# A change to a kernel

A Trainium2 kernel in Tile for eight cores. Each change is traced through the code before it is run; then its result is given, and at the end why.

## The inputs

From the reference program:

~~~python
kernel_name = 'mk_adj_resnorm_d2_adj_r2_95c6bc'
_drawn_inputs = setup_float32
def setup_float32(seed: int=0):
    np.random.seed(seed)
    _w = jnp.asarray
    def _rec_inputs():
        import jax
        import jax.numpy as jnp
        _gk = jax.random.key(0)
        x = -0.0002928 + 1 * jax.random.normal(jax.random.fold_in(_gk, 1), (2048, 512), jnp.float32)
        _a = jax.random.bernoulli(jax.random.fold_in(_gk, 2), 0.00390625, (2048, 2048))
        _a = jnp.logical_or(_a, jnp.swapaxes(_a, -1, -2))
        _a = jnp.logical_or(_a, jnp.eye(2048, dtype=bool))
        _af = _a.astype(jnp.float32)
        adj = _af
        return (x, adj)
    x, adj = _rec_inputs()
    def _L0_gnn_setup():
        import jax, jax.numpy as jnp
        import numpy as np
        N = 2048
        D_IN = 512
        H = 16
        DH = D_IN // H
        ALPHA = 0.2
        MASK_VAL = -65500.0
        key = jax.random.key(0)
        ks = jax.random.split(key, 7)
        x = jax.random.normal(ks[0], (N, D_IN), dtype=jnp.float32)
        adj = jax.random.randint(ks[1], (N, N), 0, 2).astype(jnp.float32)
        s = 1.0 / np.sqrt(D_IN)
        W_seq = jax.random.normal(ks[2], (D_IN, D_IN), dtype=jnp.float32) * s
        a1 = jax.random.normal(ks[3], (DH,), dtype=jnp.float32) / np.sqrt(DH)
        a2 = jax.random.normal(ks[4], (DH,), dtype=jnp.float32) / np.sqrt(DH)
        W_out = jax.random.normal(ks[5], (D_IN, D_IN), dtype=jnp.float32) * s
        b_out = jax.random.normal(ks[6], (D_IN,), dtype=jnp.float32) * 0.01
        return {'x': x, 'adj': adj, 'W_seq': W_seq, 'a1': a1, 'a2': a2, 'W_out': W_out, 'b_out': b_out}
    _L0_gnn_all = _L0_gnn_setup()
    _L0_gnn_in = {k: v for k, v in _L0_gnn_all.items() if k in ('W_seq', 'a1', 'a2', 'W_out', 'b_out')}
    del _L0_gnn_all
    def _L1_gnn_setup():
        import jax, jax.numpy as jnp
        import numpy as np
        N = 4096
        D = 512
        def adjacent_mat(adj):
            adj = adj + jnp.eye(adj.shape[0], dtype=adj.dtype)
            deg = jnp.sum(adj, axis=1)
            dinv = jnp.where(deg > 0, deg ** (-0.5), 0.0).astype(adj.dtype)
            return dinv[:, None] * adj * dinv[None, :]
        key = jax.random.key(0)
        k1, k2 = jax.random.split(key)
        x = jax.random.normal(k1, (N, D), dtype=jnp.float32)
        Coefficient2 = 1e-08 * jnp.ones((N, N), dtype=jnp.float32)
        A = jax.random.uniform(k2, (N, N), dtype=jnp.float32)
        return {'x': x, 'Coefficient2': Coefficient2, 'A': A}
    _L1_gnn_all = _L1_gnn_setup()
    _L1_gnn_in = {k: v for k, v in _L1_gnn_all.items() if k in ()}
    del _L1_gnn_all
    return {'x': x, 'adj': adj, 'L0_gnn_W_seq': _L0_gnn_in['W_seq'], 'L0_gnn_a1': _L0_gnn_in['a1'], 'L0_gnn_a2': _L0_gnn_in['a2'], 'L0_gnn_W_out': _L0_gnn_in['W_out'], 'L0_gnn_b_out': _L0_gnn_in['b_out']}
def setup_float32(seed=0):
    import zlib
    import numpy as np
    out = dict(_drawn_inputs(seed))
    spreads = {}
    factors = {}
    for name, (base, spread) in spreads.items():
        noise = np.random.default_rng([zlib.crc32(name.encode()), seed]).standard_normal(out[name].shape)
        drawn = base * np.exp(spread * noise) if base else spread * noise
        out[name] = jnp.asarray(drawn.astype(out[name].dtype))
    for name, factor in factors.items():
        out[name] = (out[name] * factor).astype(out[name].dtype)
    return out
def setup_inputs():
    return {k: jnp.asarray(v).astype(jnp.bfloat16) for k, v in setup_float32(0).items()}
~~~

## The kernel

This version passes the check below.

~~~python
from concourse import mybir
import concourse.bass as bass
from concourse.masks import make_identity
A = mybir.AluOpType
AF = mybir.ActivationFunctionType
BF = mybir.dt.bfloat16
F32 = mybir.dt.float32
AX = mybir.AxisListType
N, D, H, DH = 2048, 512, 16, 32
NI = 256
CLAMP = 40.0
LIMIT = 40.0
VW = H * (DH + 1)
VS = VW + 2
VR = VS + 2 * H
PATTERN = ("CBAA", "CBDB")
BIG = 2.0 ** 100
def input_shard_spec():
    return {"x": (("core_a", "core_b", "hbm"), None)}
def kernel(tc, ins, outs):
    nc = tc.nc
    x, adj, W, a1, a2, Wo, bo = (ins[k] for k in (
        "x", "adj", "L0_gnn_W_seq", "L0_gnn_a1", "L0_gnn_a2", "L0_gnn_W_out", "L0_gnn_b_out"))
    out = outs[0]
    with (
        tc.sbuf_pool(name="const", bufs=1) as cp,
        tc.sbuf_pool(name="big", bufs=1) as bp,
        tc.sbuf_pool(name="work", bufs=2) as wp,
        tc.sbuf_pool(name="relu", bufs=3) as rp,
        tc.sbuf_pool(name="R", bufs=6) as Rp,
        tc.sbuf_pool(name="exact", bufs=1) as xp,
        tc.psum_pool(name="pu", bufs=6) as pu,
        tc.psum_pool(name="pacc", bufs=1) as pacc,
    ):
        pm = pu
        Wt = bp.tile([128, 4, 512], BF, name="Wt")
        ab = cp.tile([128, 2, DH], BF, name="ab")
        nc.scalar.dma_start(out=ab[:, 0, :], in_=a1[:].partition_broadcast(128))
        nc.scalar.dma_start(out=ab[:, 1, :], in_=a2[:].partition_broadcast(128))
        nc.sync.dma_start(out=Wt[:], in_=W[:, :].rearrange("(t p) f -> p t f", p=128))
        xI = bp.tile([128, 2, 512], BF, name="xI")
        nc.sync.dma_start(out=xI[:], in_=x[:, :].rearrange("(t p) f -> p t f", p=128))
        pid = nc.sync.partition_id()
        arow = bp.tile([128, 2, N], BF, name="arow")
        for t in range(2):
            nc.sync.dma_start(out=arow[:, t, :], in_=adj[bass.ds(pid * NI + t * 128, 128), :])
        U16 = mybir.dt.uint16
        GT = bp.tile([128, 8, NI], BF, name="GT")
        V = bp.tile([128, 2, 8, VR], U16, name="V")
        Z = bp.tile([128, 2, 8, 512], BF, name="Z")
        Y = bp.tile([128, 2, 8, 512], BF, name="Y")
        O = bp.tile([128, 2, 8, 512], BF, name="O")
        ET = mybir.EngineType
        ENGS = {ET.PE, ET.DVE, ET.Activation, ET.Pool}
        with tc.collective(replica_groups=[list(range(8))], shared_outs=[GT[:], V[:], Z[:], Y[:], O[:]], sems=9) as cc:
            sm = cc.sems
            adjT = bp.tile([128, 16, NI], BF, name="adjT")
            warms = []
            SumT = bp.tile([128, 16, NI], BF, name="SumT")
            acl = bp.tile([128, 16, NI], BF, name="acl")
            def warm(n, out=None, rhs=None):
                if out is None:
                    warms.append(pm.tile([128, 512], F32, tag="m", name=f"warm{len(warms)}"))
                    out = warms[-1][:]
                if rhs is None:
                    rhs = zeros[:, 0:out.shape[1]]
                for _ in range(n):
                    nc.tensor.matmul(out, lhsT=zeros[:, 0:128], rhs=rhs, start=True, stop=True)
            def adj_block(t, tt, eng):
                pt = pm.tile([128, 8, 128], BF, tag="m", name=f"at{t}{tt}")
                for c in range(8):
                    nc.tensor.transpose(pt[:, c, :], arow[:, t, (2 * c + tt) * 128:(2 * c + tt + 1) * 128], ident[:])
                dst = adjT[:].rearrange("p (c two) i -> p two c i", two=2)[:, tt, :, t * 128:(t + 1) * 128]
                return eng(dst, pt[:])
            def sums(j4):
                d = nc.vector.tensor_tensor(out=SumT[:, 4 * j4:4 * j4 + 4, :], in0=acl[:, 4 * j4:4 * j4 + 4, :], in1=adjT[:, 4 * j4:4 * j4 + 4, :], op=A.add)
                tc.add_manual_dep(d.ins, last_mask.ins.name, mybir.DependencyInfo(mybir.DependencyClass.Sync, mybir.DependencyReason.DATA), reason="after the attention")
            sched = tc.manual_schedule(engines=ENGS)
            sched.__enter__()
            Wa = cp.tile([128, 4, 2, 128], BF, name="Wa")
            zeros = cp.tile([128, 512], BF, name="zeros")
            nc.vector.memset(zeros[:], 0.0)
            warm(7)
            nc.vector.memset(Wa[:], 0.0)
            ident = cp.tile([128, 128], BF, name="ident")
            make_identity(nc, ident[:])
            ones_bf = cp.tile([128, 128], BF, name="ones_bf")
            nc.vector.memset(ones_bf[:], 1.0)
            mhalf = cp.tile([128, 2], F32, name="mhalf")
            nc.vector.memset(mhalf[:], -0.5)
            degs = cp.tile([128, 2, 2], F32, name="degs")
            nc.vector.memset(degs[:], 1.0)
            Wl = cp.tile([128, 4, 2, H], BF, name="Wl")
            ohs = cp.tile([128, DH], F32, name="ohs")
            nc.vector.tensor_reduce(out=ohs[:], in_=ident[:].rearrange("p (r c) -> p c r", r=4), axis=AX.X, op=A.add)
            neg4 = cp.tile([128, 1], F32, name="neg4")
            nc.vector.tensor_scalar(out=neg4[:], in0=ohs[:, 4:5], scalar1=-1.0, scalar2=None, op0=A.mult)
            nc.vector.memset(neg4[32:64, :], 0.0)
            ohq = cp.tile([128, 4], F32, name="ohq")
            nc.vector.tensor_reduce(out=ohq[:], in_=ident[:].rearrange("p (q c) -> p q c", q=4), axis=AX.X, op=A.add)
            acol = cp.tile([128, 2], F32, name="acol")
            apr = cp.tile([128, 2, DH], F32, name="apr")
            nc.vector.tensor_tensor(out=apr[:], in0=ab[:], in1=ohs[:].unsqueeze(1).to_broadcast([128, 2, DH]), op=A.mult)
            nc.vector.tensor_reduce(out=acol[:], in_=apr[:], axis=AX.X, op=A.add)
            blk = cp.tile([128, 2, 4], BF, name="blk")
            for a in range(2):
                nc.vector.tensor_scalar(out=blk[:, a, :], in0=ohq[:], scalar1=acol[:, a:a + 1], scalar2=None, op0=A.mult)
            WT = bp.tile([128, 4, 512], BF, name="WT")
            for f in range(4):
                pt = pm.tile([128, 512], BF, tag="m", name=f"WTp{f}")
                for k in range(4):
                    nc.tensor.transpose(pt[:, k * 128:(k + 1) * 128], Wt[:, k, f * 128:(f + 1) * 128], ident[:])
                (nc.scalar.copy if f % 2 else nc.vector.tensor_copy)(WT[:, f, :], pt[:])
            xT = bp.tile([128, 4, NI], BF, name="xT")
            for kk in range(2):
                pt = pm.tile([128, 2, 256], BF, tag="m", name=f"xTp{kk}")
                for k in range(2):
                    for t in range(2):
                        nc.tensor.transpose(pt[:, k, t * 128:(t + 1) * 128], xI[:, t, (2 * kk + k) * 128:(2 * kk + k + 1) * 128], ident[:])
                (nc.scalar.copy if kk else nc.vector.tensor_copy)(xT[:, 2 * kk:2 * kk + 2, :], pt[:])
            wa = pm.tile([128, 4, 4, 2, 4], F32, tag="m", name="wa")
            for k in range(4):
                for f in range(4):
                    nc.tensor.matmul(wa[:, k, f].rearrange("p a q -> p (a q)"), lhsT=WT[:, f, k * 128:(k + 1) * 128],
                                     rhs=blk[:].rearrange("p a q -> p (a q)"), start=True, stop=True)
            Wh = Wa[:].rearrange("p k a (r c) -> p k a r c", c=32)[:, :, :, :, 0:4]
            nc.vector.tensor_copy(Wh[:, :, 1], wa[:, :, :, 1, :])
            nc.scalar.copy(Wh[:, :, 0], wa[:, :, :, 0, :])
            for a in (1, 0):
                nc.vector.tensor_tensor(out=Wl[:, :, a, :].rearrange("p k (r q) -> p k r q", q=4), in0=wa[:, :, :, a, :], in1=Wh[:, :, a], op=A.subtract)
            Vown = bp.tile([128, 2, VR], U16, name="Vown")
            nc.gpsimd.memset(Vown[:, :, VW:VS].bitcast(BF), 1.0)
            s1 = cp.tile([128, 2, H], F32, name="s1")
            s2c = cp.tile([128, 2, H], F32, name="s2c")
            Fih = cp.tile([128, 2, H], F32, name="Fih")
            GTown = bp.tile([128, NI], BF, name="GTown")
            CT = bp.tile([128, NI], BF, name="CT")
            def padded(a, dst):
                pt = pm.tile([128, NI], F32, tag="m", name=f"pad{a}")
                for k in range(4):
                    nc.tensor.matmul(pt[:], lhsT=Wa[:, k, a, :], rhs=xT[:, k, :], start=(k == 0), stop=(k == 3))
                nc.scalar.activation(dst, pt[:], AF.Exp, scale=0.8)
            def scores(a):
                scp = pm.tile([128, 2, H], F32, tag="m", name=f"scp{a}")
                for t in range(2):
                    o = scp[:, t, :]
                    for k in range(4):
                        lhsT = xT[:, k, t * 128:(t + 1) * 128]
                        nc.tensor.matmul(o.rearrange("p (r q) -> p r q", q=4), lhsT=lhsT,
                                         rhs=Wa[:, k, a, :].rearrange("p (r c) -> p r c", c=32)[:, :, 0:4], start=(k == 0), stop=False)
                        nc.tensor.matmul(o, lhsT=lhsT, rhs=Wl[:, k, a, :], start=False, stop=(k == 3))
                return scp
            def seq(t):
                ps = pm.tile([128, 512], F32, tag="m", name=f"seq{t}")
                for k in range(4):
                    nc.tensor.matmul(ps[:], lhsT=xT[:, k, t * 128:(t + 1) * 128], rhs=Wt[:, k, :], start=(k == 0), stop=(k == 3))
                Vh = Vown[:, t, 0:VW].bitcast(BF).rearrange("p (h d) -> p h d", h=H)
                nc.scalar.copy(Vh[:, :, DH], Fih[:, t, :])
                nc.vector.tensor_tensor(out=Vh[:, :, 0:DH], in0=ps[:].rearrange("p (h d) -> p h d", h=H),
                                        in1=Fih[:, t, :].unsqueeze(2).to_broadcast([128, H, DH]), op=A.mult)
                cc.remote_dma_broadcast_einops(V[:, t], Vown[:, t], remote_sem=sm[1 + t], repeat="R p f -> S p R f")
            off_edge = bp.tile([128, 2, 2, 4, 128], BF, name="off_edge")
            for t in range(2):
                for tt in range(2):
                    nc.gpsimd.tensor_scalar(out=off_edge[:, t, tt], in0=arow[:, t, :].rearrange("p (c two tt i) -> p c two tt i", two=2, tt=2, i=128)[:, :, 1, tt, :],
                                            scalar1=BIG, scalar2=-BIG, op0=A.mult, op1=A.add)
            padded(1, GTown[:])
            cc.remote_dma_broadcast_einops(GT[:], GTown[:], remote_sem=sm[0], repeat="R p f -> S p R f")
            s2p = scores(1)
            nc.vector.tensor_scalar(out=s2c[:], in0=s2p[:], scalar1=CLAMP, scalar2=-CLAMP, op0=A.min, op1=A.max)
            nc.scalar.activation(Fih[:], s2c[:], AF.Exp, scale=0.2)
            nc.vector.tensor_copy(Vown[:, :, VS:].bitcast(F32), s2p[:])
            padded(0, CT[:])
            seq(0)
            rhsA = bp.tile([128, 4, NI], BF, name="rhsA")
            for q in range(4):
                nc.vector.tensor_scalar(out=rhsA[:, q, :], in0=CT[:], scalar1=ohs[:, q:q + 1], scalar2=neg4[:], op0=A.mult, op1=A.add)
            adj_block(0, 0, nc.scalar.copy)
            seq(1)
            adj_block(0, 1, nc.vector.tensor_copy)
            s1p = scores(0)
            nc.scalar.copy(s1[:], s1p[:])
            cc.wait_inc(sm[0], 16, acquire=[GT[:]])
            for t in range(2):
                cc.wait_inc(sm[1 + t], 16, acquire=[V[:, t]])
            Wot = bp.tile([128, 4, 512], BF, name="Wot")
            brow = cp.tile([1, 512], BF, name="brow")
            x1 = bp.tile([128, 2, 512], F32, name="x1")
            zown = bp.tile([128, 2, 512], BF, name="zown")
            dz = bp.tile([128, 2, 512], F32, name="dz")
            yown = bp.tile([128, 2, 512], BF, name="yown")
            oown = bp.tile([128, 2, 512], BF, name="oown")
            def layernorm(dst, src):
                st = wp.tile([128, 6], F32, tag="st")
                nc.vector.bn_stats(out=st[:], in_=src)
                mv = wp.tile([128, 2], F32, tag="mv")
                nc.vector.bn_aggr(out=mv[:], in_=st[:])
                rs = wp.tile([128, 1], F32, tag="rs")
                nc.vector.tensor_scalar(out=rs[:], in0=mv[:, 1:2], scalar1=1e-5, scalar2=None, op0=A.add)
                nc.gpsimd.tensor_tensor(out=rs[:], in0=rs[:], in1=mhalf[:, 0:1], op=A.pow)
                nc.vector.tensor_scalar(out=dst, in0=src, scalar1=mv[:, 0:1], scalar2=rs[:], op0=A.subtract, op1=A.mult)
            steps = [(t, j) for t in range(2) for j in range(16)]
            accs, Rs, rls, banks = {}, {}, {}, {}
            hns = {}
            def vh(tt, c, h):
                return V[:, tt, c, 0:VW].bitcast(BF)[:, h * 33:h * 33 + 33]
            def rank(s):
                t, j = steps[s]
                tt, c = divmod(j, 8)
                kinds = PATTERN[s % len(PATTERN)]
                banks[s] = [pu.tile([128, 512], F32, tag="m", name=f"u{s}_{r}") for r in range(4)]
                for r in range(4):
                    nc.tensor.matmul(banks[s][r][:].rearrange("p (q i) -> p q i", q=4),
                                     lhsT=GT[32 * r:32 * r + 32, c, tt * 128:(tt + 1) * 128],
                                     rhs=rhsA[32 * r:32 * r + 32, :, t * 128:(t + 1) * 128], start=True, stop=(kinds[r] != "D"))
                for r in range(4):
                    if kinds[r] == "D":
                        nc.tensor.matmul(banks[s][r][:].rearrange("p (q i) -> p q i", q=4), lhsT=off_edge[:, t, tt, c // 2, :],
                                         rhs=ident[:].unsqueeze(1).to_broadcast([128, 4, 128]), start=False, stop=True)
            def mask_of(s):
                t, j = steps[s]
                tt, c = divmod(j, 8)
                return adjT[:, 2 * c + tt, t * 128:(t + 1) * 128]
            def mask4(s, n=4):
                return mask_of(s).unsqueeze(1).to_broadcast([128, n, 128])
            def slot(s, r):
                tiles = Rs[s]
                return tiles[r][:] if r < 2 else tiles[2][:, 4 * (r - 2):4 * (r - 2) + 4, :]
            def weights(s):
                kinds = PATTERN[s % len(PATTERN)]
                Rs[s] = [Rp.tile([128, 4, 128], BF, tag="R0", name=f"R{s}_0"), Rp.tile([128, 4, 128], BF, tag="R1", name=f"R{s}_1"),
                         Rp.tile([128, 8, 128], BF, tag="R2", name=f"R{s}_2")]
                r0 = rp.tile([128, 4, 128], BF, tag="r0", name=f"rl{s}_0")
                r2 = rp.tile([128, 8, 128], BF, tag="r2", name=f"rl{s}_2")
                rls[s] = [r0[:], None, r2[:, 0:4, :], r2[:, 4:8, :], r2]
                for r in range(4):
                    uv = banks[s][r][:].rearrange("p (q i) -> p q i", q=4)
                    if kinds[r] == "B":
                        nc.vector.scalar_tensor_tensor(out=slot(s, r), in0=uv, scalar=1.0 if r == 1 else 0.0, in1=mask4(s), op0=A.max, op1=A.mult)
                    else:
                        nc.scalar.activation(slot(s, r) if kinds[r] == "D" else rls[s][r], uv, AF.Relu)
                        if kinds[r] == "C":
                            nc.gpsimd.tensor_tensor(out=slot(s, r), in0=rls[s][r], in1=mask4(s), op=A.mult)
            def masks(s):
                kinds = PATTERN[s % len(PATTERN)]
                if kinds[2:] == "AA":
                    return nc.vector.tensor_tensor(out=Rs[s][2][:], in0=rls[s][4][:], in1=mask4(s, 8), op=A.mult)
                for r in range(4):
                    if kinds[r] == "A":
                        nc.vector.tensor_tensor(out=slot(s, r), in0=rls[s][r], in1=mask4(s), op=A.mult)
            def new_acc(t):
                if t not in accs:
                    accs[t] = pacc.tile([128, 2, 512], F32, tag="acc", name=f"acc{t}")
                return accs[t]
            def attend(s):
                t, j = steps[s]
                tt, c = divmod(j, 8)
                acc = new_acc(t)
                for k, w in ((0, 132), (1, 265)):
                    nc.tensor.matmul(acc[:, k, 0:w], lhsT=mask_of(s), rhs=V[:, tt, c, k * 264:k * 264 + w].bitcast(BF),
                                     start=(j == 0), stop=False)
                if t == 0 and 4 <= j:
                    for i in range(4 * (j - 4), 4 * (j - 4) + 4):
                        src, half = ((adjT, 1), (acl, 0), (acl, 1))[i // 16]
                        nc.tensor.matmul(acc[:, 0, 264 + half:265 + half], lhsT=src[:, i % 16, half * 128:(half + 1) * 128], rhs=ones_bf[:, 0:1],
                                         start=False, stop=False)
                for h in (4, 5, 6, 7, 8, 9, 10, 11, 12, 13, 14, 15, 0, 1, 2, 3):
                    k, hh = divmod(h, 8)
                    nc.tensor.matmul(acc[:, k, hh * 33:hh * 33 + 33], lhsT=slot(s, h // 4)[:, h % 4, :],
                                     rhs=vh(tt, c, h),
                                     start=False, stop=(j == 15 and h in (15, 3)))
            dinv = cp.tile([128, 2], F32, name="dinv")
            hdinv = cp.tile([128, 2], F32, name="hdinv")
            deg = cp.tile([128, 2], F32, name="deg")
            gpos = cp.tile([128, 2], F32, name="gpos")
            def degrees():
                nc.scalar.activation(deg[:], accs[0][:, 0, 264:266], AF.Copy, bias=1.0, scale=0.5)
                nc.scalar.activation(deg[:, 0:1], accs[0][:, 1, 264:265], AF.Identity, bias=deg[:, 0:1], scale=0.5)
            def degrees2():
                nc.vector.tensor_scalar(out=gpos[:], in0=deg[:], scalar1=0.0, scalar2=None, op0=A.is_gt)
                nc.vector.tensor_scalar(out=deg[:], in0=deg[:], scalar1=1e-30, scalar2=None, op0=A.max)
                nc.gpsimd.tensor_tensor(out=dinv[:], in0=deg[:], in1=mhalf[:], op=A.pow)
            def degrees3():
                nc.vector.tensor_scalar(out=degs[:, :, 0], in0=gpos[:], scalar1=-1e30, scalar2=1e30, op0=A.mult, op1=A.add)
                nc.vector.tensor_tensor(out=degs[:, :, 0], in0=degs[:, :, 0], in1=deg[:], op=A.max)
                nc.vector.tensor_tensor(out=dinv[:], in0=dinv[:], in1=gpos[:], op=A.mult)
                nc.vector.tensor_scalar(out=hdinv[:], in0=dinv[:], scalar1=0.5, scalar2=None, op0=A.mult)
            okc = cp.tile([1, 1], mybir.dt.int32, name="okc")
            big = cp.tile([128, 2], F32, name="big")
            ok = cp.tile([128, 2], BF, name="ok")
            okps = {}
            def guard(k):
                if k == 0:
                    nc.vector.tensor_reduce(out=big[:, 0:1], in_=V[:, :, :, VS:].bitcast(F32), axis=AX.XYZ, op=A.max, apply_absolute_value=True)
                    nc.vector.tensor_reduce(out=big[:, 1:2], in_=s1[:], axis=AX.XY, op=A.max, apply_absolute_value=True)
                elif k == 1:
                    nc.vector.tensor_scalar(out=ok[:], in0=big[:], scalar1=LIMIT, scalar2=None, op0=A.is_le)
                elif k == 2:
                    okps[0] = ps = pm.tile([1, 1], F32, tag="m", name="okps")
                    for i in range(2):
                        nc.tensor.matmul(ps[:], lhsT=ok[:, i:i + 1], rhs=ones_bf[:, 0:1], start=(i == 0), stop=(i == 1))
                    nc.scalar.copy(okc[:], ps[:])
                else:
                    return nc.values_load(okc[0:1, 0:1], min_val=0, max_val=256)
            hids, hTs, es, pss, accs_sb, mvs, rss = {}, {}, {}, {}, {}, {}, {}
            def evac(t):
                accs_sb[t] = a_sb = wp.tile([128, H, DH + 1], F32, tag="accsb", name=f"accsb{t}")
                for b in range(2):
                    nc.scalar.copy(a_sb[:, 8 * b:8 * b + 8, :], accs[t][:, b, 0:264].rearrange("p (h d) -> p h d", h=8))
            def exact(t):
                acc = accs[1]
                id32 = xp.tile([128, 128], F32, name=f"id32{t}", tag="id32")
                nc.vector.tensor_copy(id32[:], ident[:])
                off = xp.tile([128, N], BF, name=f"off{t}", tag="off")
                nc.vector.tensor_scalar(out=off[:], in0=arow[:, t, :], scalar1=-1.0, scalar2=None, op0=A.add)
                for b in range(2):
                    z264 = zeros[:, 0:264]
                    if t == 0:
                        nc.tensor.matmul(acc[:, b, 0:264], lhsT=zeros[:, 0:128], rhs=z264, start=False, stop=True)
                    nc.tensor.matmul(acc[:, b, 0:264], lhsT=zeros[:, 0:128], rhs=z264, start=True, stop=False)
                for h in range(H):
                    u = xp.tile([128, N], F32, name=f"xu{t}{h}", tag="xu")
                    def s2_row(q, n):
                        ps = pm.tile([128, 512], F32, tag="m", name=f"xs{t}{h}{q}{n}")
                        for k in range(4):
                            c, tt = divmod(4 * q + k, 2)
                            nc.tensor.matmul(ps[:, k * 128:(k + 1) * 128],
                                             lhsT=V[:, tt, c, VS + 2 * h:VS + 2 * h + 2].bitcast(F32).to_broadcast([128, 128]), rhs=id32[:],
                                             start=True, stop=True)
                        return ps
                    for q in range(4):
                        nc.vector.tensor_scalar(out=u[:, q * 512:(q + 1) * 512], in0=s2_row(q, 0)[:], scalar1=s1[:, t, h:h + 1], scalar2=None, op0=A.add)
                    nc.vector.scalar_tensor_tensor(out=u[:], in0=u[:], scalar=0.2, in1=u[:], op0=A.mult, op1=A.max)
                    nc.vector.scalar_tensor_tensor(out=u[:], in0=off[:], scalar=65500.0, in1=u[:], op0=A.mult, op1=A.add)
                    mx = wp.tile([128, 1], F32, tag="xm", name=f"xm{t}{h}")
                    nc.vector.tensor_reduce(out=mx[:], in_=u[:], axis=AX.X, op=A.max)
                    nc.vector.tensor_scalar(out=u[:], in0=u[:], scalar1=mx[:], scalar2=None, op0=A.subtract)
                    for q in range(4):
                        f = xp.tile([128, 512], F32, name=f"xf{t}{h}{q}", tag="xf")
                        nc.vector.tensor_scalar(out=f[:], in0=s2_row(q, 1)[:], scalar1=CLAMP, scalar2=-CLAMP, op0=A.min, op1=A.max)
                        uq = u[:, q * 512:(q + 1) * 512]
                        nc.vector.scalar_tensor_tensor(out=uq, in0=f[:], scalar=-0.2, in1=uq, op0=A.mult, op1=A.add)
                    w = [rp.tile([128, 8, 128], BF, tag="r2", name=f"xw{t}{h}{b}") for b in range(2)]
                    for b in range(2):
                        nc.scalar.activation(w[b][:].rearrange("p k i -> p (k i)"), u[:, b * 1024:(b + 1) * 1024], AF.Exp)
                    for q in range(4):
                        pt = pm.tile([128, 4, 128], BF, tag="m", name=f"xt{t}{h}{q}")
                        for k in range(4):
                            nc.tensor.transpose(pt[:, k, :], w[q // 2][:, 4 * (q % 2) + k, :], ident[:])
                        wT = rp.tile([128, 4, 128], BF, tag="r0", name=f"xwT{t}{h}{q}")
                        nc.vector.tensor_copy(wT[:], pt[:])
                        for k in range(4):
                            c, tt = divmod(4 * q + k, 2)
                            nc.tensor.matmul(acc[:, h // 8, (h % 8) * 33:(h % 8) * 33 + 33], lhsT=wT[:, k, :],
                                             rhs=vh(tt, c, h), start=False, stop=(t == 0 and h % 8 == 7 and q == 3 and k == 3))
            def norm(t, psum=False):
                rec = wp.tile([128, H], F32, tag="rec")
                hids[t] = hid = wp.tile([128, H, DH], BF, tag="hid", name=f"hid{t}")
                if not psum:
                    nc.vector.reciprocal(rec[:], accs_sb[t][:, :, DH])
                    nc.vector.tensor_tensor(out=hid[:], in0=accs_sb[t][:, :, 0:DH], in1=rec[:].unsqueeze(2).to_broadcast([128, H, DH]), op=A.mult)
                    return
                for b in range(2):
                    av = accs[1][:, b, 0:264].rearrange("p (h d) -> p h d", h=8)
                    nc.vector.reciprocal(rec[:, 8 * b:8 * b + 8], av[:, :, DH])
                    nc.vector.tensor_tensor(out=hid[:, 8 * b:8 * b + 8, :], in0=av[:, :, 0:DH],
                                            in1=rec[:, 8 * b:8 * b + 8].unsqueeze(2).to_broadcast([128, 8, DH]), op=A.mult)
            def hidT(t):
                hTs[t] = hT = wp.tile([128, 4, 128], BF, tag="hT", name=f"hT{t}")
                hv = hids[t][:].rearrange("p h d -> p (h d)")
                for b in range(2):
                    pt = pm.tile([128, 2, 128], BF, tag="m", name=f"ht{t}{b}")
                    for d in range(2):
                        nc.tensor.transpose(pt[:, d, :], hv[:, (2 * b + d) * 128:(2 * b + d + 1) * 128], ident[:])
                    nc.scalar.copy(hT[:, 2 * b:2 * b + 2, :], pt[:])
            def wout(t, part):
                cols = slice(part * 256, part * 256 + 256)
                ps = pm.tile([128, 256], F32, tag="m", name=f"wo{t}{part}")
                nc.tensor.matmul(ps[:], lhsT=ones_bf[0:1, :], rhs=brow[:, cols], start=True, stop=False)
                for dt in range(4):
                    nc.tensor.matmul(ps[:], lhsT=hTs[t][:, dt, :], rhs=Wot[:, dt, cols], start=False, stop=(dt == 3))
                if part == 0:
                    if t not in es:
                        es[t] = wp.tile([128, 512], F32, tag="e", name=f"e{t}")
                    if t not in accs_sb:
                        accs_sb[t] = wp.tile([128, H, DH + 1], F32, tag="accsb", name=f"accsb{t}")
                    pss[t] = accs_sb[t][:].rearrange("p h d -> p (h d)")[:, 0:512]
                nc.scalar.activation(es[t][:, cols], ps[:], AF.Exp)
                nc.scalar.activation(pss[t][:, cols], ps[:], AF.Relu)
            def resid(t, part):
                e = es[t]
                if part == 0:
                    nc.vector.scalar_tensor_tensor(out=e[:], in0=e[:], scalar=1.0, in1=xI[:, t, :], op0=A.min, op1=A.add)
                elif part == 1:
                    nc.vector.tensor_tensor(out=e[:], in0=pss[t], in1=e[:], op=A.add)
                elif part == 2:
                    st = wp.tile([128, 6], F32, tag="st")
                    nc.vector.bn_stats(out=st[:], in_=e[:])
                    mv = mvs.setdefault(t, None) or wp.tile([128, 2], F32, tag="mv", name=f"mv{t}")
                    mvs[t] = mv
                    nc.vector.bn_aggr(out=mv[:], in_=st[:])
                else:
                    mv = mvs[t]
                    rs = rss.setdefault(t, None) or wp.tile([128, 2], F32, tag="rs2", name=f"rs2_{t}")
                    rss[t] = rs
                    nc.vector.tensor_scalar(out=rs[:], in0=mv[:, 1:2].to_broadcast([128, 2]), scalar1=1e-5, scalar2=None, op0=A.add)
                    nc.vector.tensor_tensor(out=rs[:], in0=rs[:], in1=degs[:, t, :], op=A.mult)
                    nc.gpsimd.tensor_tensor(out=rs[:], in0=rs[:], in1=mhalf[:], op=A.pow)
            def make_z(t):
                e, mv, rs = es[t], mvs[t], rss[t]
                nc.vector.tensor_scalar(out=zown[:, t, :], in0=e[:], scalar1=mv[:, 0:1], scalar2=rs[:, 0:1], op0=A.subtract, op1=A.mult)
            def send_z(t):
                cc.remote_dma_broadcast_einops(Z[:, t], zown[:, t, :], remote_sem=sm[3 + t], repeat="R p f -> S p R f")
            def keep_x1(t):
                e, mv, rs = es[t], mvs[t], rss[t]
                nc.vector.tensor_scalar(out=x1[:, t, :], in0=e[:], scalar1=mv[:, 0:1], scalar2=rs[:, 1:2], op0=A.subtract, op1=A.mult)
                nc.vector.tensor_scalar(out=dz[:, t, :], in0=zown[:, t, :], scalar1=dinv[:, t:t + 1], scalar2=None, op0=A.mult)
            LAG = 5
            for s in range(32):
                rank(s)
                if s >= LAG:
                    attend(s - LAG)
                weights(s)
                if s >= 2:
                    masks(s - 2)
                if s == 2:
                    late = adj_block(1, 0, nc.scalar.copy)
                    for d in (nc.sync.dma_start(out=acl[:], in_=adj[:, bass.ds(pid * NI, NI)].rearrange("(t p) f -> p t f", p=128)),
                              nc.sync.dma_start(out=Wot[:], in_=Wo[:, :].rearrange("(t p) f -> p t f", p=128)),
                              nc.sync.dma_start(out=brow[:], in_=bo[:].unsqueeze(0))):
                        tc.add_manual_dep(d.ins, late.ins.name, mybir.DependencyInfo(mybir.DependencyClass.Sync, mybir.DependencyReason.DATA), reason="late load")
                if s == 3:
                    adj_block(1, 1, nc.scalar.copy)
                if s < 3:
                    warm(4, new_acc(0)[:, 0, 264:512])
                if s == 15 + LAG:
                    degrees()
                if s == 17 + LAG:
                    degrees2()
                if s == 19 + LAG:
                    degrees3()
                if s in (8, 9, 10):
                    guard(s - 8)
                if s == 15 + LAG:
                    evac(0)
                if s == 16 + LAG:
                    norm(0)
                if s == 17 + LAG:
                        hidT(0)
                if s in (18 + LAG, 19 + LAG):
                    wout(0, s - 18 - LAG)
                if 20 + LAG <= s < 24 + LAG:
                    resid(0, s - 20 - LAG)
                if s == 25 + LAG:
                    make_z(0)
                if s == 31:
                    okv = guard(3)
            last_mask = masks(30)
            masks(31)
            sched.__exit__(None, None, None)
            with tc.If(okv < 256, preferred_fallthrough_block=False):
                exact(0)
                norm(0, True)
                hidT(0)
                for part in range(2):
                    wout(0, part)
                for part in range(4):
                    resid(0, part)
                make_z(0)
                exact(1)
                nc.vector.memset(V[:], 0)
                for s in range(32 - LAG, 32):
                    for tile in Rs[s]:
                        nc.gpsimd.memset(tile[:], 0.0)
            with tc.manual_schedule(engines=ENGS):
                send_z(0)
                for s in range(32 - LAG, 32):
                    attend(s)
                keep_x1(0)
                for j4 in range(2):
                    sums(j4)
                norm(1, True)
                for j4 in range(2, 4):
                    sums(j4)
                hidT(1)
                for part in range(2):
                    wout(1, part)
                for part in range(4):
                    resid(1, part)
                make_z(1)
                send_z(1)
                keep_x1(1)
                def propagate(pss, lhs, src, tt):
                    for t in range(2):
                        for r in range(8):
                            nc.tensor.matmul(pss[t][:], lhsT=lhs[:, 2 * r + tt, t * 128:(t + 1) * 128], rhs=src[:, tt, r, :],
                                             start=(tt == 0 and r == 0), stop=(tt == 1 and r == 7))
                ps = [pm.tile([128, 512], F32, tag="m", name=f"y1_{t}") for t in range(2)]
                for tt in range(2):
                    cc.wait_inc(sm[3 + tt], 16, acquire=[Z[:, tt]])
                    propagate(ps, SumT, Z, tt)
                for t in range(2):
                    nc.vector.scalar_tensor_tensor(out=yown[:, t, :], in0=ps[t][:], scalar=hdinv[:, t:t + 1], in1=dz[:, t, :], op0=A.mult, op1=A.add)
                    cc.remote_dma_broadcast_einops(Y[:, t], yown[:, t, :], remote_sem=sm[5 + t], repeat="R p f -> S p R f")
                ps = [pm.tile([128, 512], F32, tag="m", name=f"y2_{t}") for t in range(2)]
                for tt in range(2):
                    cc.wait_inc(sm[5 + tt], 16, acquire=[Y[:, tt]])
                    propagate(ps, adjT, Y, tt)
                for t in range(2):
                    e = wp.tile([128, 512], F32, tag="e", name=f"f{t}")
                    nc.vector.tensor_tensor(out=e[:], in0=ps[t][:], in1=x1[:, t, :], op=A.add)
                    layernorm(oown[:, t, :], e[:])
                    cc.remote_dma_broadcast_einops(O[:, t], oown[:, t, :], remote_sem=sm[7 + t], repeat="R p f -> S p R f")
            for t in range(2):
                cc.wait_inc(sm[7 + t], 16, acquire=[O[:, t]])
        ov = out[:, :].rearrange("(r t p) f -> t p r f", t=2, p=128)
        for t in range(2):
            nc.sync.dma_start(out=ov[t], in_=O[:, t])
~~~

## The check

Each version is built for the chip and then run in the instruction-level simulator with its race detector on. The run must end, and the outputs must be finite and agree with the reference within bounds. A version can fail by a data race, a semaphore race, a deadlock, NaN or inf, wrong values, a read of memory that it has not written, or a refusal by the build. The simulator fills memory that was never written with NaN and refuses most reads of bytes that still belong to an earlier tile. Tile gives a tile its slot at its first write; tiles of one tag take their slots in the order in which the code first writes them, while other ready work may be reordered; a deadlock over slots is found when the kernel is built.

## Change 1, to the kernel above

~~~diff
--- before.py
+++ after.py
@@ -9,6 +9,7 @@
 N, D, H, DH = 2048, 512, 16, 32
 NI = 256
 CLAMP = 40.0
+GMAX = 2.0 ** 46
 LIMIT = 40.0
 VW = H * (DH + 1)
 VS = VW + 2
@@ -52,7 +53,7 @@
         O = bp.tile([128, 2, 8, 512], BF, name="O")
         ET = mybir.EngineType
         ENGS = {ET.PE, ET.DVE, ET.Activation, ET.Pool}
-        with tc.collective(replica_groups=[list(range(8))], shared_outs=[GT[:], V[:], Z[:], Y[:], O[:]], sems=9) as cc:
+        with tc.collective(replica_groups=[list(range(8))], shared_outs=[GT[:], V[:], Z[:], Y[:], O[:]], sems=15) as cc:
             sm = cc.sems
             adjT = bp.tile([128, 16, NI], BF, name="adjT")
             warms = []
@@ -140,6 +141,7 @@
                 for k in range(4):
                     nc.tensor.matmul(pt[:], lhsT=Wa[:, k, a, :], rhs=xT[:, k, :], start=(k == 0), stop=(k == 3))
                 nc.scalar.activation(dst, pt[:], AF.Exp, scale=0.8)
+                nc.vector.tensor_scalar(out=dst, in0=dst, scalar1=GMAX, scalar2=1.0 / GMAX, op0=A.min, op1=A.max)
             def scores(a):
                 scp = pm.tile([128, 2, H], F32, tag="m", name=f"scp{a}")
                 for t in range(2):
@@ -171,6 +173,9 @@
             nc.scalar.activation(Fih[:], s2c[:], AF.Exp, scale=0.2)
             nc.vector.tensor_copy(Vown[:, :, VS:].bitcast(F32), s2p[:])
             padded(0, CT[:])
+            s1p = scores(0)
+            nc.scalar.copy(s1[:], s1p[:])
+            nc.vector.tensor_reduce(out=Vown[:, :, VW + 1].bitcast(BF), in_=s1p[:], axis=AX.X, op=A.max, apply_absolute_value=True)
             seq(0)
             rhsA = bp.tile([128, 4, NI], BF, name="rhsA")
             for q in range(4):
@@ -178,8 +183,6 @@
             adj_block(0, 0, nc.scalar.copy)
             seq(1)
             adj_block(0, 1, nc.vector.tensor_copy)
-            s1p = scores(0)
-            nc.scalar.copy(s1[:], s1p[:])
             cc.wait_inc(sm[0], 16, acquire=[GT[:]])
             for t in range(2):
                 cc.wait_inc(sm[1 + t], 16, acquire=[V[:, t]])
@@ -292,7 +295,7 @@
             def guard(k):
                 if k == 0:
                     nc.vector.tensor_reduce(out=big[:, 0:1], in_=V[:, :, :, VS:].bitcast(F32), axis=AX.XYZ, op=A.max, apply_absolute_value=True)
-                    nc.vector.tensor_reduce(out=big[:, 1:2], in_=s1[:], axis=AX.XY, op=A.max, apply_absolute_value=True)
+                    nc.vector.tensor_reduce(out=big[:, 1:2], in_=V[:, :, :, VW + 1].bitcast(BF), axis=AX.XY, op=A.max, apply_absolute_value=True)
                 elif k == 1:
                     nc.vector.tensor_scalar(out=ok[:], in0=big[:], scalar1=LIMIT, scalar2=None, op0=A.is_le)
                 elif k == 2:
@@ -315,8 +318,6 @@
                 nc.vector.tensor_scalar(out=off[:], in0=arow[:, t, :], scalar1=-1.0, scalar2=None, op0=A.add)
                 for b in range(2):
                     z264 = zeros[:, 0:264]
-                    if t == 0:
-                        nc.tensor.matmul(acc[:, b, 0:264], lhsT=zeros[:, 0:128], rhs=z264, start=False, stop=True)
                     nc.tensor.matmul(acc[:, b, 0:264], lhsT=zeros[:, 0:128], rhs=z264, start=True, stop=False)
                 for h in range(H):
                     u = xp.tile([128, N], F32, name=f"xu{t}{h}", tag="xu")
@@ -352,7 +353,7 @@
                         for k in range(4):
                             c, tt = divmod(4 * q + k, 2)
                             nc.tensor.matmul(acc[:, h // 8, (h % 8) * 33:(h % 8) * 33 + 33], lhsT=wT[:, k, :],
-                                             rhs=vh(tt, c, h), start=False, stop=(t == 0 and h % 8 == 7 and q == 3 and k == 3))
+                                             rhs=vh(tt, c, h), start=False, stop=(h % 8 == 7 and q == 3 and k == 3))
             def norm(t, psum=False):
                 rec = wp.tile([128, H], F32, tag="rec")
                 hids[t] = hid = wp.tile([128, H, DH], BF, tag="hid", name=f"hid{t}")
@@ -409,8 +410,8 @@
             def make_z(t):
                 e, mv, rs = es[t], mvs[t], rss[t]
                 nc.vector.tensor_scalar(out=zown[:, t, :], in0=e[:], scalar1=mv[:, 0:1], scalar2=rs[:, 0:1], op0=A.subtract, op1=A.mult)
-            def send_z(t):
-                cc.remote_dma_broadcast_einops(Z[:, t], zown[:, t, :], remote_sem=sm[3 + t], repeat="R p f -> S p R f")
+            def send_z(t, n=0):
+                cc.remote_dma_broadcast_einops(Z[:, t], zown[:, t, :], remote_sem=sm[3 + t + n], repeat="R p f -> S p R f")
             def keep_x1(t):
                 e, mv, rs = es[t], mvs[t], rss[t]
                 nc.vector.tensor_scalar(out=x1[:, t, :], in0=e[:], scalar1=mv[:, 0:1], scalar2=rs[:, 1:2], op0=A.subtract, op1=A.mult)
@@ -453,66 +454,66 @@
                     resid(0, s - 20 - LAG)
                 if s == 25 + LAG:
                     make_z(0)
-                if s == 31:
-                    okv = guard(3)
             last_mask = masks(30)
             masks(31)
-            sched.__exit__(None, None, None)
-            with tc.If(okv < 256, preferred_fallthrough_block=False):
-                exact(0)
-                norm(0, True)
-                hidT(0)
-                for part in range(2):
-                    wout(0, part)
-                for part in range(4):
-                    resid(0, part)
-                make_z(0)
-                exact(1)
-                nc.vector.memset(V[:], 0)
-                for s in range(32 - LAG, 32):
-                    for tile in Rs[s]:
-                        nc.gpsimd.memset(tile[:], 0.0)
-            with tc.manual_schedule(engines=ENGS):
-                send_z(0)
-                for s in range(32 - LAG, 32):
-                    attend(s)
-                keep_x1(0)
-                for j4 in range(2):
-                    sums(j4)
-                norm(1, True)
-                for j4 in range(2, 4):
-                    sums(j4)
-                hidT(1)
-                for part in range(2):
-                    wout(1, part)
-                for part in range(4):
-                    resid(1, part)
-                make_z(1)
-                send_z(1)
-                keep_x1(1)
-                def propagate(pss, lhs, src, tt):
-                    for t in range(2):
-                        for r in range(8):
-                            nc.tensor.matmul(pss[t][:], lhsT=lhs[:, 2 * r + tt, t * 128:(t + 1) * 128], rhs=src[:, tt, r, :],
-                                             start=(tt == 0 and r == 0), stop=(tt == 1 and r == 7))
-                ps = [pm.tile([128, 512], F32, tag="m", name=f"y1_{t}") for t in range(2)]
+            for s in range(32 - LAG, 32):
+                attend(s)
+            send_z(0)
+            keep_x1(0)
+            norm(1, True)
+            for j4 in range(4):
+                sums(j4)
+            hidT(1)
+            for part in range(2):
+                wout(1, part)
+            for part in range(4):
+                resid(1, part)
+            make_z(1)
+            send_z(1)
+            keep_x1(1)
+            def propagate(pss, lhs, src, tt):
+                for t in range(2):
+                    for r in range(8):
+                        nc.tensor.matmul(pss[t][:], lhsT=lhs[:, 2 * r + tt, t * 128:(t + 1) * 128], rhs=src[:, tt, r, :],
+                                         start=(tt == 0 and r == 0), stop=(tt == 1 and r == 7))
+            def second_layer(sems, n):
+                ps = [pm.tile([128, 512], F32, tag="m", name=f"y1_{n}{t}") for t in range(2)]
                 for tt in range(2):
-                    cc.wait_inc(sm[3 + tt], 16, acquire=[Z[:, tt]])
+                    cc.wait_inc(sems[tt], 16, acquire=[Z[:, tt]])
                     propagate(ps, SumT, Z, tt)
                 for t in range(2):
                     nc.vector.scalar_tensor_tensor(out=yown[:, t, :], in0=ps[t][:], scalar=hdinv[:, t:t + 1], in1=dz[:, t, :], op0=A.mult, op1=A.add)
-                    cc.remote_dma_broadcast_einops(Y[:, t], yown[:, t, :], remote_sem=sm[5 + t], repeat="R p f -> S p R f")
-                ps = [pm.tile([128, 512], F32, tag="m", name=f"y2_{t}") for t in range(2)]
+                    cc.remote_dma_broadcast_einops(Y[:, t], yown[:, t, :], remote_sem=sems[2 + t], repeat="R p f -> S p R f")
+                ps = [pm.tile([128, 512], F32, tag="m", name=f"y2_{n}{t}") for t in range(2)]
                 for tt in range(2):
-                    cc.wait_inc(sm[5 + tt], 16, acquire=[Y[:, tt]])
+                    cc.wait_inc(sems[2 + tt], 16, acquire=[Y[:, tt]])
                     propagate(ps, adjT, Y, tt)
                 for t in range(2):
-                    e = wp.tile([128, 512], F32, tag="e", name=f"f{t}")
+                    e = wp.tile([128, 512], F32, tag="e", name=f"f{n}{t}")
                     nc.vector.tensor_tensor(out=e[:], in0=ps[t][:], in1=x1[:, t, :], op=A.add)
                     layernorm(oown[:, t, :], e[:])
-                    cc.remote_dma_broadcast_einops(O[:, t], oown[:, t, :], remote_sem=sm[7 + t], repeat="R p f -> S p R f")
+                    cc.remote_dma_broadcast_einops(O[:, t], oown[:, t, :], remote_sem=sems[4 + t], repeat="R p f -> S p R f")
+            second_layer(sm[3:9], 0)
+            okv = guard(3)
+            sched.__exit__(None, None, None)
             for t in range(2):
                 cc.wait_inc(sm[7 + t], 16, acquire=[O[:, t]])
+            with tc.If(okv < 256, preferred_fallthrough_block=False):
+                accs[1] = pacc.tile([128, 2, 512], F32, tag="acc", name="accx")
+                for t in range(2):
+                    exact(t)
+                    norm(t, True)
+                    hidT(t)
+                    for part in range(2):
+                        wout(t, part)
+                    for part in range(4):
+                        resid(t, part)
+                    make_z(t)
+                    send_z(t, 6)
+                    keep_x1(t)
+                second_layer(sm[9:15], 1)
+                for t in range(2):
+                    cc.wait_inc(sm[13 + t], 16, acquire=[O[:, t]])
         ov = out[:, :].rearrange("(r t p) f -> t p r f", t=2, p=128)
         for t in range(2):
             nc.sync.dma_start(out=ov[t], in_=O[:, t])
~~~

### Trace

1. The diff, in order.
 - `GMAX` is added, and `sems` goes from 9 to 15.
 - `padded` gains an in-place VectorE clamp on `GTown` and `CT`.
 - `scores(0)` and the copy to `s1` move before `seq(0)`. A new `tensor_reduce` writes `Vown[:, :, VW + 1]`.
 - `guard(0)` reads `V[:, :, :, VW + 1]` instead of `s1`.
 - `exact` drops its closing matmul and sets `stop` for both values of t.
 - `send_z` gains a semaphore offset `n`.
 - The `If` moves behind the whole second layer and becomes a recomputation of both t, with a new PSUM tile `accx` (tag `acc`), `second_layer(sm[9:15], 1)` and its own waits. The memsets of `V` and `Rs` go.
 - `second_layer` becomes a function; its tiles use tags `m`, `e`, `st`, `mv`, `rs`.

2. Clamp: `dst` is `GTown[:]` or `CT[:]`, bf16 [128, 256] in SBUF, with two immediates, on VectorE. The activation writes it first. The broadcast of `GTown` and the `rhsA` build come after it in the code and read the clamped tile, so Tile's dependency covers them. 2^46 and 2^-46 are exact in bf16, and the drawn scores stay far inside. Closed.

3. Column 529: `VW` = 16 · 33 = 528, `VS` = 530, `VR` = 562. The memset fills 528 and 529 with 1.0, and the reduce then overwrites 529. Does a matmul consume 529? `attend` takes k=0: 0..131, k=1: 264..528. `vh` for h=15 ends at 527. Column 529 is read by the guard alone. The reduce takes `s1p` [128, 2, 16] from PSUM and yields [128, 2] with step 562, a maximum rather than a sum. It precedes both `seq` calls, so both broadcasts of `Vown[:, t]` carry it.

4. Guard: `V[:, :, :, 529]` is [128, 2, 8] reduced over XY to [128, 1]. All cores hold the same gathered V, so `okv` is equal on all eight and they take or skip the `If` together. The guard steps still run at s = 8, 9, 10, after the waits on `sm[1]` and `sm[2]`. `values_load` reads `okc`, written at step s=10.

5. `exact`: the group of `acc1` is now ended by `attend(31)` with `stop` at h = 15 and h = 3, and those attends are in the main schedule. `accx` is a new tile on the single `acc` slot, so its first write follows the reads of `norm(1, True)`. The `start=True` zero matmul covers columns 0..263 of each of two banks, and the head groups add with `start=False`. The Trainium skill's PSUM page says a matmul without `first_mm` adds where the bit is set, and the zero matmul sets those columns. For t=1 the same tile restarts after `norm(0, True)` read it. Closed.

6. Remote buffers: could a second `send_z(0, 6)` overwrite a peer's Z while it still reads it? Each core enters the `If` after `cc.wait_inc(sm[7 + t], 16, ...)` for both t. A peer's O broadcast follows its read of Y through `propagate(ps, adjT, Y, tt)`, and its Y broadcast follows its read of Z. Having both O parts from all peers implies Z and Y are consumed everywhere. The second round uses 9..14: Z on 9 and 10, Y on 11 and 12, O on 13 and 14. Each is distinct from the first round, so no wait can be met by the other round's increments.

7. Pool tags across the moved `If`. Which tiles made in the main path are touched again inside the `If`? `wout` says `if t not in es: es[t] = wp.tile([128, 512], F32, tag="e", ...)`. `es[0]` is created at s = 23 and `es[1]` in `wout(1, 0)`. The dictionary is not cleared, so `wout(0, 0)` and `wout(1, 0)` in the `If` write those very tiles, and `resid`, `make_z` and `keep_x1` read them. Both tiles therefore have accessors until the `If`.

8. Pool `work` has `bufs=2`, so tag `e` has two slots: `e0` and `e1`. `second_layer(sm[3:9], 0)` next makes `e = wp.tile([128, 512], F32, tag="e", name=f"f{n}{t}")`, so `f00` is the third tile of the tag. Its first write, `nc.vector.tensor_tensor(out=e[:], in0=ps[t][:], in1=x1[:, t, :], op=A.add)`, needs a slot. A tile is released after all its accessors; `e0`'s last is in the `If`, and so is `e1`'s.

9. Could `f00` be scheduled after the `If`, or the `If` before it? The `If` is a discrete unit, and its code follows `second_layer(sm[3:9], 0)` and the waits on `sm[7]` and `sm[8]`. Those waits need the O broadcasts, which read `oown`, which comes from `layernorm(oown[:, t, :], e[:])` on `f00` and `f01`. So `f00` waits for the `If`, and the `If` waits for `f00`. In the earlier version the `If` preceded the `f` tiles in the code, so both `e` tiles were finished by then and two slots sufficed.

10. The same on tag `mv`: `mvs.setdefault(t, None) or wp.tile(..., tag="mv", ...)` keeps `mv0` and `mv1` for the `If`, while `layernorm` in the main path makes a third `mv` between. It is a second cycle of the same kind. Tag `accsb` has only `accsb0` and `accsb1`, and `rs2` only two tiles, so neither blocks. Tags `st` and `rec` make a fresh tile at each call, and `hid` and `hT` are reassigned at each call, so they rotate freely.

11. Whether the branch is taken at run time does not matter, since slots are settled over the built code, with the `If` body counted. The other places close: the clamp, the guard column, the semaphores and the PSUM restart. What is certain on every schedule is the slot cycle on `e`, repeated on `mv`. The forecast is a deadlock over slots, found when the kernel is built.

Verdict before the run: it deadlocks (chance of passing: 6 in 100).

### Result

The version deadlocked.

~~~text
concourse.bass_interp.DeadlockException: Deadlock detected!
Tile f00_1823 (needed by I-1824, InstTensorTensor from kernel.py::493) is waiting for a slot of tag 'e' of pool 'work' (bufs=2); all of that tag's slots are held by e0_1280, e1_1721.
If the tiles on a line above must be live at the same time, raise bufs= for their tag or give some of them another tag.
Core 0, ins I-1826, InstBNStats from kernel.py::198 deadlocked waiting for instruction I-1824, InstTensorTensor from kernel.py::493 to complete in instruction I-1826
Core 0, ins I-1828, InstBNStatsAggregate from kernel.py::200 deadlocked waiting for instruction I-1826, InstBNStats from kernel.py::198 to complete in instruction I-1828
Core 0, ins I-1830, InstTensorScalarPtr from kernel.py::202 deadlocked waiting for instruction I-1828, InstBNStatsAggregate from kernel.py::200 to complete in instruction I-1830
Core 0, ins I-1831, InstTensorTensor from kernel.py::203 deadlocked waiting for instruction I-1830, InstTensorScalarPtr from kernel.py::202 to complete in instruction I-1831
Core 0, ins I-1832, InstTensorScalarPtr from kernel.py::204 deadlocked waiting for instruction I-1824, InstTensorTensor from kernel.py::493 to complete in instruction I-1832
Core 0, ins I-1832, InstTensorScalarPtr from kernel.py::204 deadlocked waiting for instruction I-1828, InstBNStatsAggregate from kernel.py::200 to complete in instruction I-1832
Core 0, ins I-1832, InstTensorScalarPtr from kernel.py::204 deadlocked waiting for instruction I-1831, InstTensorTensor from kernel.py::203 to complete in instruction I-1832
Core 0, ins I-1832, InstTensorScalarPtr from kernel.py::204 deadlocked waiting for instruction I-1830, InstTensorScalarPtr from kernel.py::202 to start in instruction I-1832
Core 0, ins I-1833, InstRemoteDMABroadcastHostgenTriggerAnt from kernel.py::495 deadlocked waiting for instruction I-1832, InstTensorScalarPtr from kernel.py::204 to complete in instruction I-1833
Core 0, ins I-1
~~~

## Trying a fix

Steps 7 to 10 found it: f00_1823, needed by I-1824, asks for an 'e' slot while e0_1280 and e1_1721 stay live into the If. Step 10's mv cycle is the same slip. A repair must give the If its own e and mv tiles.

~~~diff
--- before.py
+++ after.py
@@ -500,4 +500,6 @@
                 cc.wait_inc(sm[7 + t], 16, acquire=[O[:, t]])
             with tc.If(okv < 256, preferred_fallthrough_block=False):
+                es.clear()
+                mvs.clear()
                 accs[1] = pacc.tile([128, 2, 512], F32, tag="acc", name="accx")
                 for t in range(2):
~~~

After the clears, e0, e1, mv0 and mv1 end with keep_x1 in the main path, so f00 and f01 get slots; the If then makes fresh tiles after them. No space is added, and rs2 and accsb never exceed two tiles. The remaining risk is a fault that the deadlock hid: the arm's six semaphores padded at the join, its sends, or the accx slot. The drawn scores should leave the arm untaken, which favours a pass. Chance of passing: 77 in 100.

The patched version passed the check.

The run confirms that `f00` now gets its slot and that no further fault shows; the patched version was not run on a chip. The patch cures the fault and gives up neither an overlap nor part of the change. `mvs.clear()` was not tested alone. "A repair must give the If its own e and mv tiles" is too strong: another tag for the `f` tiles and for `layernorm`'s `mv` would also break both cycles.

## Why change 1 failed

The rule, from the check's text and step 8: a tile gets its slot at its first write, and the slot comes back only after the old tile's last accessor. The `If` cannot go first: its `keep_x1` rewrites `x1`, which the add into `f00` reads.

In the passing kernel the `If` and both `keep_x1` calls stood before the `f` tiles in the code, so both `e` tiles were finished by then.

On a chip. The build stops while the instructions are being ordered, so no program exists and nothing reaches a chip.

The trace in hindsight. The trace's forecast was right, by the right cause: steps 7 and 8 decided it.

Step 6 is false in "Each core enters the `If` after `cc.wait_inc(sm[7 + t], 16, ...)`": by default that call executes nothing and gates later accesses of O. Z is covered otherwise: f00 needs all Y, and peers send Y after reading Z.

Step 9 holds the `If` by "Those waits need the O broadcasts"; the rewrite of `x1` in the `If` holds it too.

Step 10's `mv` cycle follows from the code, but no run shows it alone; the patched version clears `mvs` as well as `es`. The second round inside the `If` is left open: no printed line shows the branch taken.

To carry over. When a conditional block is moved behind code that makes further tiles of a tag, count the tiles the block still reuses through dictionaries such as `es` and `mvs` as live until it, and compare with `bufs`.
